# Two graph layers with edge aggregation, layer normalisation and residual node updates

A Trainium2 kernel in raw Bass, and a series of changes to it. Each change is traced through the code, then its result is given.

The kernel processes 206250 edges on 6250 nodes in 202 groups of 1024 edges, the last one padded, eight chunks of 128 per group, and `edge_pass` is its main loop. For each group the sync engine loads records and keys, the vector engine builds comparison matrices such as `same`, and the scalar engine prepares each chunk's payload in `pay`. The tensor engine multiplies `same` with the payload into rotating PSUM banks, the scalar engine copies the sums to `sums`, and the GpSimd queue scatters them with accumulate into four tables. Most per-group buffers have two halves indexed by `h`, and counting semaphores such as `paid`, `summed`, `staged`, `added` and `group_done` order the engines. The other functions compute degrees, dense products, normalisation and table folding around these passes.

## The inputs

The reference program's inputs, by name, type and shape:

~~~text
x: float32 [6250, 128]
src: int32 [206250]
dst: int32 [206250]
edge_attr_128: float32 [206250, 128]
edge_weight: float32 [206250]
L0_gnn_kernel: float32 [128, 128]
L0_gnn_bias: float32 [128]
L1_gnn_W_fwd: float32 [256, 128]
L1_gnn_b_fwd: float32 [128]
L1_gnn_W_back: float32 [256, 128]
L1_gnn_b_back: float32 [128]
L1_gnn_gamma: float32 [128]
L1_gnn_beta: float32 [128]
~~~

## The kernel

This version passes the check below. Parts that the changes do not touch are left out, as marked.

~~~python
from contextlib import ExitStack
import numpy as np
import concourse.bass as bass
from concourse import mybir
F32 = mybir.dt.float32
BF16 = mybir.dt.bfloat16
I16 = mybir.dt.int16
I32 = mybir.dt.int32
ALU = mybir.AluOpType
ACT = mybir.ActivationFunctionType
AX_X = mybir.AxisListType.X
N = 6250
E = 206250
F = 128
P = 128
NP, NT = 125, 50
J = 8
GE = P * J
NG = 2 * -(-E // (2 * GE))
EP = NG * GE
FULL = E // GE
EC = EP // P
ROWFULL, ROWTAIL = divmod(E, EC)
TAILP, TAILJ = divmod(E - FULL * GE, J)
PADKEY = N
SPARE = N + 1
ROWS = 6400
REC = 4
K = 4
LN_EPS = 1e-5
AGG_EPS = 1e-7
SLOPE = 0.01
WJ = 2 * J
SLOTS = 64
STEP = 4
NEAR = 16 * -(-(E // STEP + 1) // 16)
TILES = ROWS // P
HI = -(-N // P)
SUPER = TILES // 2
PAIRS = P
HH = 2 * HI
ROUND = 12582912.0
NODE_CUTS = (slice(0, 120), slice(120, NP))
EDGE_CUTS = (slice(0, 112), slice(112, ROWFULL))
def semaphores(nc, ctx, prefix):
    taken = []
    def sem(name):
        taken.append(nc.alloc_semaphore(prefix + name))
        return taken[-1]
    def clear():
        nc.clear_and_free_semaphores(taken)
        nc.all_engine_barrier()
    ctx.callback(clear)
    return sem
class Net:
    pass
def setup_and_degrees(nc, d):
    with ExitStack() as ctx:
        sb = lambda name, shape, dt=F32: ctx.enter_context(nc.sbuf_tensor(name, shape, dt))
        sem = semaphores(nc, ctx, "setup_")
        CUT = 10
# ... lines 62 to 109 left out
        AT, THEN = 20, 36
        SECTIONS = ((1, AT, "offsets"), (AT, THEN, "deviations"), (THEN, NG // 4, None))
        block = ctx.enter_context(nc.Block())
        @block.sync
        def _(sp):
# ... lines 115 to 139 left out
            sp.dma_start(groups(d.dst_offset), rel16[:]).then_inc(stored, 16)
            sp.dma_start(d.rec.rearrange("g p r -> p g r"), rec[:].rearrange("p g r j -> p g (r j)")).then_inc(stored, 16)
            sp.wait_ge(g_ready, 1)
            for cut in NODE_CUTS:
# ... lines 144 to 147 left out
        def _(pool):
            nc.gpsimd.memset(d.ident[:], 0.0).then_inc(ident_ready, 1)
            nc.gpsimd.memset(d.ones[:], 1.0).then_inc(iota_ready, 1)
            nc.gpsimd.iota(iota_i[:], pattern=[[1, P]], base=0, channel_multiplier=0).then_inc(iota_ready, 1)
            nc.gpsimd.iota(d.part_i[:], pattern=[[0, J]], base=0, channel_multiplier=1).then_inc(iota_ready, 1)
            pool.wait_ge(ident_ready, 1)
            nc.gpsimd.affine_select(out=d.ident[:], in_=d.ident[:], compare_op=ALU.not_equal, fill=1.0, base=0,
# ... lines 155 to 161 left out
        def _(act):
            act.wait_ge(x_in, 32)
            for t in range(NT):
                if t >= 2:
                    act.wait_ge(sums_ready, t - 1)
                nc.scalar.activation(scratch[:, t % 2, :], x[:, t, :], ACT.Copy, accum_out=stat[:, 0, t:t + 1]).then_inc(sums_ready, 1)
            act.wait_ge(mean_ready, 1)
            for t in range(NT):
                act.wait_ge(sums_ready, NT + t - 1)
                nc.scalar.activation(scratch[:, t % 2, :], x[:, t, :], ACT.Square, bias=stat[:, 0, t:t + 1], accum_out=stat[:, 1, t:t + 1]).then_inc(sums_ready, 1)
            act.wait_ge(var_ready, 1)
            nc.scalar.activation(stat[:, 2, :], stat[:, 1, :], ACT.Sqrt).then_inc(std_ready, 1)
# ... lines 174 to 179 left out
        def _(dve):
            count = [0]
            def link(ins):
                count[0] += 1
                ins.then_inc(done, 1)
                dve.wait_ge(done, count[0])
# ... lines 186 to 213 left out
            nc.vector.tensor_copy(w_parts[:, 2, :, :], twice(row_f[:]))
            nc.vector.tensor_copy(numbers[:], d.iota[:]).then_inc(parts_ready, 1)
            dve.wait_ge(parts_ready, 1)
            def offsets():
                dve.wait_ge(base_ready, 1)
                link(nc.vector.tensor_copy(base_b[:], spread[:, 0:NG]))
                nc.vector.tensor_copy(d.base_i[:], base_b[0:1, :])
                nc.vector.tensor_tensor(rel_f, dst_f, base_b[:].unsqueeze(2).to_broadcast([P, NG, J]), ALU.subtract).then_inc(rec_ready, 1)
                dve.wait_ge(rec_ready, 1)
                nc.vector.tensor_copy(rel16[:], rel_f).then_inc(rec_ready, 1)
# ... lines 224 to 228 left out
                dve.wait_ge(sums_ready, NT)
                nc.vector.tensor_scalar(stat[:, 0, :], stat[:, 0, :], -1.0 / F, None, ALU.mult).then_inc(mean_ready, 1)
            def deviations():
                dve.wait_ge(wide_summed, 1)
                nc.vector.tensor_scalar(d.windowed[:], spread[0:1, 256:257], 0.5, None, ALU.is_lt)
                dve.wait_ge(sums_ready, 2 * NT)
                nc.vector.tensor_scalar(stat[:, 1, :], stat[:, 1, :], 1.0 / F, LN_EPS, ALU.mult, ALU.add).then_inc(var_ready, 1)
                dve.wait_ge(std_ready, 1)
                link(nc.vector.reciprocal(stat[:, 1, :], stat[:, 2, :]))
                nc.vector.tensor_tensor(stat[:, 0, :], stat[:, 0, :], stat[:, 1, :], ALU.mult).then_inc(scale_ready, 1)
            def one_hots(i, h):
                n = 2 * i + h
                pair = lambda t, width: t[:, bass.ds(WJ * n, WJ), :].unsqueeze(2).to_broadcast([P, WJ, width // 2, 2])
                counted = lambda width: numbers[:, 0:width].rearrange("p (c two) -> p c two", two=2).unsqueeze(1).to_broadcast([P, WJ, width // 2, 2])
                for m, cols in enumerate((col_w[:, h, :, 3, :], col_hot[:, h, :, :])):
                    nc.vector.tensor_tensor(in_twos(cols), counted(NT), pair(col_of[:, m, :, :], NT), ALU.is_equal).then_inc(step, 1)
                    nc.vector.tensor_tensor(in_twos(row_hot[:, h, m, :, :]), counted(P), pair(row_of[:, m, :, :], P), ALU.is_equal)
                dve.wait_ge(step, 2 * n + 1)
                for part in range(3):
                    last = nc.vector.tensor_tensor(in_twos(col_w[:, h, :, part, :]), in_twos(col_w[:, h, :, 3, :]), pair(w_parts[:, part, :, :], NT), ALU.mult)
                last.then_inc(hot_ready, 1)
# ... lines 250 to 268 left out
            link(nc.vector.tensor_scalar(has_edge[:], deg[:], 0.0, None, ALU.is_gt))
            nc.vector.tensor_scalar(deg[:], deg[:], 1e-30, None, ALU.max).then_inc(var_ready, 1)
            dve.wait_ge(std_ready, 2)
            link(nc.vector.reciprocal(stat[:, 0, :], stat[:, 2, :]))
            link(nc.vector.tensor_tensor(d.dinv[:], stat[:, 0, :], has_edge[:], ALU.mult))
            dve.wait_ge(normed, NT)
            nc.vector.tensor_tensor(x[:], x[:], d.dinv[:].unsqueeze(2).to_broadcast([NP, NT, F]), ALU.mult).then_inc(g_ready, 1)
        @block.tensor
        def _(pe):
            def offsets():
                pe.wait_ge(rec_in, 16 * 3)
                pe.wait_ge(iota_ready, 3)
                nc.tensor.matmul(spread[:, 0:NG], d.ones[0:1, :], dst_f[0:1, :, 0], start=True, stop=True).then_inc(base_ready, 1)
                pe.wait_ge(wide_ready, 1)
                nc.tensor.matmul(spread[0:1, 256:257], wide[:, 2:3], d.ones[:, 0:1], start=True, stop=True).then_inc(wide_summed, 1)
            def chunks(i, h, first, last):
                pe.wait_ge(hot_ready, 2 * i + h + 1)
                for j in range(WJ):
                    ends = dict(start=first and j == 0, stop=last and j == WJ - 1)
                    nc.tensor.matmul(hist[:, 0:4 * NT], row_hot[:, h, 0, j, :], col_w[:, h, j, :, :].rearrange("p s n -> p (s n)"), **ends)
                    done_with = nc.tensor.matmul(hist_dst[:, 0:NT], row_hot[:, h, 1, j, :], col_hot[:, h, j, :], **ends)
                done_with.then_inc(hist_ready if last else hot_used, 1)
# ... lines 291 to 299 left out
def edge_pass(nc, d, name, rows_from, row_at, key_row, tables, weighted=False, attr=False, window_sums=False):
# ... lines 301 to 303 left out
    with ExitStack() as ctx:
        sb = lambda nm, shape, dt=F32: ctx.enter_context(nc.sbuf_tensor(f"{name}_{nm}", shape, dt))
        sem = semaphores(nc, ctx, name + "_")
        rec = sb("rec", [P, 2, REC, J])
        key_b = sb("key_b", [P, 2, P, J], I16)
        same = sb("same", [P, 2, J, P])
        earlier = sb("earlier", [P, J, P])
        before = sb("before", [P, J])
        to_f = sb("to_f", [P, J])
        to_i = sb("to_i", [P, 2, J], I32)
        pay = sb("pay", [P, 2, J, F])
        sums = sb("sums", [P, 2, J, width])
        if not windowed:
            at_i = sb("at_i", [P, 2, J], I32)
            rows = sb("rows", [P, 2, J, F])
        if attr:
            attrs = sb("attrs", [P, 2, J, F])
        if windowed:
            rel_b = sb("rel_b", [P, 2, P, J], BF16)
            window = sb("window", [P, 2, F])
            spread_hot = sb("spread_hot", [P, 2, J, P])
            sum_hot = sb("sum_hot", [P, 2, J, P])
        B = 4
        bank, row_bank, win_bank = d.bank[0:B], d.bank[4:6], d.bank[6:8]
        rec_in = [sem(f"rec_in{h}") for h in range(2)]
        key_in = [sem(f"key_in{h}") for h in range(2)]
        at_in = [sem(f"at_in{h}") for h in range(2)]
        attr_in = [sem(f"attr_in{h}") for h in range(2)]
        tail_in = sem("tail_in")
        rel_in = [sem(f"rel_in{h}") for h in range(2)]
        window_in = [sem(f"window_in{h}") for h in range(2)]
        rows_in = [[sem(f"rows_in{h}_{j}") for j in range(J)] for h in range(2)] if not windowed else None
        spread_ready, same_ready, sum_ready = sem("spread_ready"), sem("same_ready"), sem("sum_ready")
        step, to_ready = sem("step"), sem("to_ready")
        row_ready = sem("row_ready")
        paid = sem("paid")
        summed = sem("summed")
        group_done = sem("group_done")
        window_added = sem("window_added")
        staged = sem("staged")
        turns, load_turns = sem("turns"), sem("load_turns")
        added = [sem(f"added{k}") for k in range(K)]
        per_table = J // K
        LAST = NG // 2 - 1
        block = ctx.enter_context(nc.Block())
        def loop(eng, half):
            half(0, 0, True)
            half(0, 1, True)
            with eng.Fori(1, LAST) as i:
                half(i, 0, False)
                half(i, 1, False)
            half(LAST, 0, False)
            half(LAST, 1, False)
        def group_at(g):
            return slice(g * GE, (g + 1) * GE) if isinstance(g, int) else bass.ds(g * GE, GE)
        @block.sync
        def _(sp):
            def half(i, h, first):
                g = 2 * i + h
                if not first:
                    sp.wait_ge(to_ready, g - 1)
                    sp.sem_inc(load_turns, 1)
                    sp.wait_ge(paid, J * (g - 1))
                    sp.sem_inc(load_turns, 1)
                everywhere = lambda a: a[group_at(g)].rearrange("(o e) -> o e", o=1).to_broadcast([P, GE])
                flat = lambda t: t[:, h, :, :].rearrange("p q j -> p (q j)")
                sp.dma_start(rec[:, h, :, :].rearrange("p r j -> p (r j)"),
                             d.rec[bass.ds(g, 1), :, :].rearrange("o p r -> (o p) r")).then_inc(rec_in[h], 16)
                if windowed:
                    sp.dma_start(flat(rel_b), everywhere(d.dst_offset)).then_inc(rel_in[h], 16)
                sp.dma_start(flat(key_b), everywhere(key_lin)).then_inc(key_in[h], 16)
                if not first:
                    sp.wait_ge(group_done, g - 1)
                    sp.sem_inc(load_turns, 1)
                if windowed:
                    base = sp.value_load(d.base_i[0:1, bass.ds(g, 1)], min_val=0, max_val=N)
                    sp.dma_start(window[:, h, :], rows_from[bass.ds(base, P), :]).then_inc(window_in[h], 16)
                if not windowed:
                    sp.dma_start(at_i[:, h, :], row_at[group_at(g)].rearrange("(p j) -> p j", j=J)).then_inc(at_in[h], 16)
                if attr and not (isinstance(g, int) and g == FULL):
                    sp.dma_start(flat(attrs), d.edge_attr[group_at(g), :].rearrange("(p j) f -> p (j f)", j=J)).then_inc(attr_in[h], 16)
                if attr and isinstance(g, int) and g == FULL:
                    at = g * GE + TAILP * J
                    sp.dma_start(flat(attrs[0:TAILP]), d.edge_attr[g * GE:at, :].rearrange("(p j) f -> p (j f)", j=J)).then_inc(attr_in[h], 16)
                    sp.dma_start(attrs[TAILP:TAILP + 1, h, 0:TAILJ, :].rearrange("p j f -> p (j f)"),
                                 d.edge_attr[at:E, :].rearrange("(p j) f -> p (j f)", p=1)).then_inc(tail_in, 16)
            loop(sp, half)
        @block.gpsimd
        def _(pool):
            def gather(i, h, j, first):
                g = 2 * i + h
                if windowed:
                    return
                if j == 0:
                    pool.wait_ge(at_in[h], 16 * (i + 1))
                    if not first:
                        pool.wait_ge(group_done, g - 1)
                        pool.wait_ge(paid, J * (g - 1))
                    pool.sem_inc(turns, 1)
                nc.gpsimd.indirect_dma_start(
                    out=rows[:, h, j, :], out_offset=None, in_=rows_from,
                    in_offset=bass.IndirectOffsetOnAxis(ap=at_i[:, h, j:j + 1], axis=0)).then_inc(rows_in[h][j], 16)
            def scatter(i, h, j, first):
                g = 2 * i + h
                if j == 0:
                    pool.wait_ge(to_ready, g + 1)
                pool.wait_ge(staged, J * g + j + 1)
                if not (first and h == 0 and j < K):
                    pool.wait_ge(added[j % K], 16 * (per_table * g + j // K))
                pool.sem_inc(turns, 1)
                nc.gpsimd.indirect_dma_start(
                    out=tables[j % K], out_offset=bass.IndirectOffsetOnAxis(ap=to_i[:, h, j:j + 1], axis=0),
                    in_=sums[:, h, j, :], in_offset=None, compute_op=ALU.add).then_inc(added[j % K], 16)
            for j in range(J):
                gather(0, 0, j, True)
            for j in range(J):
                gather(0, 1, j, True)
                scatter(0, 0, j, True)
            with pool.Fori(1, NG // 2) as i:
                for j in range(J):
                    gather(i, 0, j, False)
                    scatter(i - 1, 1, j, False)
                for j in range(J):
                    gather(i, 1, j, False)
                    scatter(i, 0, j, False)
            for j in range(J):
                scatter(LAST, 1, j, False)
            for k in range(K):
                pool.wait_ge(added[k], 16 * per_table * NG)
        @block.vector
        def _(dve):
            def add_window(g, h):
                dve.wait_ge(group_done, g + 1)
                base = dve.value_load(d.base_i[0:1, bass.ds(g, 1)], min_val=0, max_val=N)
                if not isinstance(g, int) or g > 0:
                    dve.wait_ge(window_added, g)
                at = bass.ds(base, P)
                nc.vector.tensor_tensor(d.attr_sums[:, at], d.attr_sums[:, at], win_bank[h][:, 0:P], ALU.add).then_inc(window_added, 1)
            def half(i, h, first):
                g = 2 * i + h
                dve.wait_ge(rec_in[h], 16 * (i + 1))
                if not first:
                    dve.wait_ge(group_done, g - 1)
                per_edge = lambda r: rec[:, h, r, :].unsqueeze(2).to_broadcast([P, J, P])
                by_chunk = lambda t: t[:, h, :, :].rearrange("p q j -> p j q")
                if windowed:
                    dve.wait_ge(rel_in[h], 16 * (i + 1))
                    nc.vector.tensor_scalar(spread_hot[:, h, :, :], by_chunk(rel_b), d.part[:, 0:1], None, ALU.is_equal).then_inc(spread_ready, 1)
                dve.wait_ge(key_in[h], 16 * (i + 1))
                nc.vector.tensor_tensor(same[:, h, :, :], by_chunk(key_b), per_edge(key_row), ALU.is_equal).then_inc(same_ready, 1)
                if windowed:
                    nc.vector.tensor_tensor(sum_hot[:, h, :, :], d.iota[:].unsqueeze(1).to_broadcast([P, J, P]), per_edge(2),
                                            ALU.is_equal).then_inc(sum_ready, 1)
                dve.wait_ge(same_ready, g + 1)
                nc.vector.tensor_tensor(earlier[:], same[:, h, :, :], d.before_me[:].unsqueeze(1).to_broadcast([P, J, P]), ALU.mult).then_inc(step, 1)
                nc.vector.tensor_tensor(to_f[:], d.spare[:], rec[:, h, key_row, :], ALU.subtract)
                dve.wait_ge(step, 5 * g + 1)
                nc.vector.reduce_sum(before[:], earlier[:], AX_X).then_inc(step, 1)
                dve.wait_ge(step, 5 * g + 2)
                nc.vector.tensor_scalar(before[:], before[:], 0.0, None, ALU.is_gt).then_inc(step, 1)
                dve.wait_ge(step, 5 * g + 3)
                nc.vector.tensor_tensor(to_f[:], to_f[:], before[:], ALU.mult).then_inc(step, 1)
                dve.wait_ge(step, 5 * g + 4)
                nc.vector.tensor_tensor(to_f[:], to_f[:], rec[:, h, key_row, :], ALU.add).then_inc(step, 1)
                dve.wait_ge(step, 5 * g + 5)
                if not first:
                    for k in range(K):
                        dve.wait_ge(added[k], 16 * per_table * (g - 1))
                nc.vector.tensor_copy(to_i[:, h, :], to_f[:]).then_inc(to_ready, 1)
                dve.wait_ge(to_ready, g + 1)
                if windowed and not (first and h == 0):
                    add_window(g - 1, 1 - h)
            loop(dve, half)
            if windowed:
                add_window(NG - 1, 1)
        @block.tensor
        def _(pe):
            def half(i, h, first):
                g = 2 * i + h
                def spread(j):
                    if not windowed or j >= J:
                        return
                    if not (first and h == 0 and j < 2):
                        pe.wait_ge(paid, J * g + j - 1)
                    nc.tensor.matmul(row_bank[j % 2][:, 0:F], spread_hot[:, h, j, :], window[:, h, :], start=True, stop=True).then_inc(row_ready, 1)
                if windowed:
                    pe.wait_ge(spread_ready, g + 1)
                    pe.wait_ge(window_in[h], 16 * (i + 1))
                spread(0)
                spread(1)
                pe.wait_ge(same_ready, g + 1)
                if windowed:
                    pe.wait_ge(sum_ready, g + 1)
                    if not first:
                        pe.wait_ge(window_added, g - 1)
                if attr:
                    pe.wait_ge(attr_in[h], 16 * (i + 1))
                    if isinstance(i, int) and g == FULL:
                        pe.wait_ge(tail_in, 16)
                for j in range(J):
                    ends = dict(start=(j == 0), stop=(j == J - 1))
                    if window_sums:
                        nc.tensor.matmul(win_bank[h][:, 0:P], attrs[:, h, j, :], sum_hot[:, h, j, :], **ends)
                    pe.wait_ge(paid, J * g + j + 1)
                    if not (first and h == 0 and j < B):
                        pe.wait_ge(staged, J * g + j + 1 - B)
                    last = nc.tensor.matmul(bank[j % B][:, 0:F], same[:, h, j, :], pay[:, h, j, :], start=True, stop=True)
                    if attr:
                        last = nc.tensor.matmul(bank[j % B][:, F:2 * F], same[:, h, j, :], attrs[:, h, j, :], start=True, stop=True)
                    last.then_inc(summed, 1)
                    spread(j + 2)
                pe.wait_ge(summed, J * (g + 1))
                pe.sem_inc(group_done, 1)
            loop(pe, half)
        @block.scalar
        def _(act):
            def half(i, h, first):
                g = 2 * i + h
                def make_pay(j):
                    if j >= J:
                        return
                    if j == 0:
                        act.wait_ge(rec_in[h], 16 * (i + 1))
                        if not first:
                            act.wait_ge(group_done, g - 1)
                    if windowed:
                        act.wait_ge(row_ready, J * g + j + 1)
                        row = row_bank[j % 2][:, 0:F]
                    else:
                        act.wait_ge(rows_in[h][j], 16 * (i + 1))
                        row = rows[:, h, j, :]
                    if weighted:
                        nc.scalar.activation(pay[:, h, j, :], row, ACT.Copy, scale=rec[:, h, 3, j:j + 1]).then_inc(paid, 1)
                    else:
                        nc.scalar.copy(pay[:, h, j, :], row).then_inc(paid, 1)
                make_pay(0)
                for j in range(J):
                    make_pay(j + 1)
                    act.wait_ge(summed, J * g + j + 1)
                    if not first:
                        act.wait_ge(added[j % K], 16 * (per_table * (g - 2) + j // K + 1))
                    nc.scalar.copy(sums[:, h, j, :], bank[j % B][:, 0:width]).then_inc(staged, 1)
            loop(act, half)
def gcn_nodes(nc, d):
    with ExitStack() as ctx:
        sb = lambda name, shape, dt=F32: ctx.enter_context(nc.sbuf_tensor("n1_" + name, shape, dt))
        sem = semaphores(nc, ctx, "n1_")
        HT = NT // 2
        PB = 3
        acc = sb("acc", [NP, NT, F])
        part = sb("part", [NP, PB, HT, F])
        x = sb("x", [NP, NT, F])
        scaled = sb("scaled", [NP, 2, F])
        accT = sb("accT", [F, 2, NP])
        squares = sb("squares", [NP, 2, F])
        w = sb("w", [F, F])
        bias = sb("bias", [NP, F])
        stat = sb("stat", [NP, 3, NT])
        EC = E // NP
        one = sb("one", [NP, EC])
        next_one = sb("next_one", [NP, EC])
        cnt_tp = sb("cnt_tp", [TILES, P])
        cnt_pt = sb("cnt_pt", [P, TILES])
# ... lines 567 to 598 left out
        def _(sp):
            def load_part(n):
                r, k = divmod(n, K)
                if n >= PB:
                    sp.wait_ge(part_used, n - PB + 1)
                for cut in NODE_CUTS:
                    sp.dma_start(part[cut, n % PB, :, :], half(nodes(d.tab_gcn[k]), r)[cut, :, 0:F]).then_inc(part_in[n % PB], 16)
            sp.dma_start(d.count_dst.rearrange("(p t) -> p t", p=NP), d.cnt_dst[:]).then_inc(cnt_stored, 16)
            for at, t in ((0, one), (1, next_one)):
                for cut in NODE_CUTS:
                    sp.dma_start(t[cut, :], d.dst_f[at:at + E].rearrange("(p c) -> p c", p=NP)[cut, :]).then_inc(dst_in, 16)
            for cut in NODE_CUTS:
                sp.dma_start(half(acc, 0)[cut], half(nodes(d.g), 0)[cut]).then_inc(acc_in[0], 16)
# ... lines 612 to 620 left out
            sp.dma_start(w[:], d.kernel).then_inc(w_in, 16)
            sp.dma_start(bias[:], d.bias.rearrange("(o f) -> o f", o=1).to_broadcast([NP, F])).then_inc(w_in, 16)
            for cut in NODE_CUTS:
                sp.dma_start(x[cut], nodes(d.x)[cut]).then_inc(x_in, 16)
# ... lines 625 to 638 left out
        def _(pool):
            pool.wait_ge(row_ready, 1)
            pool.sem_inc(turns, 1)
            for t in range(TILES):
                nc.gpsimd.indirect_dma_start(
                    out=near[:, t, :], out_offset=None, in_=d.near,
                    in_offset=bass.IndirectOffsetOnAxis(ap=near_row_i[:, t:t + 1], axis=0)).then_inc(near_in, 16)
        @block.vector
        def _(dve):
            count = [0]
            def link(ins):
                count[0] += 1
                ins.then_inc(done, 1)
                dve.wait_ge(done, count[0])
            def starts():
# ... lines 654 to 661 left out
                link(nc.vector.reduce_sum(tile_cnt[:], cnt_tp[:], AX_X))
                nc.vector.tensor_copy(tile_cnt_b[:], tile_cnt[:].to_broadcast([TILES, P])).then_inc(cnt_ready, 1)
                dve.wait_ge(cnt_turned, 1)
                nc.vector.tensor_copy(cnt_pt[:], cnt_turn).then_inc(cnt_copied, 1)
# ... lines 666 to 695 left out
            def add_up(r):
                dve.wait_ge(acc_in[r], 32)
                for n in range(r * K, (r + 1) * K):
                    dve.wait_ge(part_in[n % PB], 32 * (n // PB + 1))
                    nc.vector.tensor_tensor(half(acc, r), half(acc, r), part[:, n % PB, :, :], ALU.add).then_inc(part_used, 1)
                    dve.wait_ge(part_used, n + 1)
            def products(r):
                for t in range(r * HT, (r + 1) * HT):
                    dve.wait_ge(prod_ready, t + 1)
                    nc.vector.scalar_tensor_tensor(scaled[:, t % 2, :], prod[t % 2][0:NP, 0:F], d.dinv[:, t:t + 1], bias[:],
                                                   ALU.mult, ALU.add).then_inc(prod_used, 1)
                    dve.wait_ge(prod_used, t + 1)
                    nc.vector.scalar_tensor_tensor(x[:, t, :], scaled[:, t % 2, :], 0.0, x[:, t, :], ALU.max, ALU.add,
                                                   accum_out=stat[:, 0, t:t + 1]).then_inc(x1_ready, 1)
                dve.wait_ge(x1_ready, HT * (r + 1))
                here = slice(r * HT, (r + 1) * HT)
                nc.vector.tensor_scalar(stat[:, 0, here], stat[:, 0, here], -1.0 / F, None, ALU.mult).then_inc(mean_ready, 1)
            starts()
            add_up(0)
# ... lines 715 to 720 left out
            dve.wait_ge(squared, NT)
            nc.vector.tensor_scalar(stat[:, 1, :], stat[:, 1, :], 1.0 / F, LN_EPS, ALU.mult, ALU.add).then_inc(var_ready, 1)
            dve.wait_ge(std_ready, 1)
            link(nc.vector.reciprocal(stat[:, 1, :], stat[:, 2, :]))
            dve.wait_ge(mean_ready, 2)
            nc.vector.tensor_tensor(stat[:, 0, :], stat[:, 0, :], stat[:, 1, :], ALU.mult).then_inc(scale_ready, 1)
        @block.tensor
        def _(pe):
# ... lines 729 to 731 left out
            nc.tensor.matmul(start_bank, after_me[:], cnt_pt[:], start=True, stop=False)
            nc.tensor.matmul(start_bank, tile_cnt_b[:], after_me[0:TILES, 0:TILES], start=False, stop=True).then_inc(start_ready, 1)
            pe.wait_ge(bad_ready, 1)
            nc.tensor.matmul(bad_sum, bad[:, 0:1], d.ones[:, 0:1], start=True, stop=True).then_inc(bad_summed, 1)
            def turn(t):
                if t >= 2:
                    pe.wait_ge(accT_ready, t - 1)
                nc.tensor.transpose(turned_at(t), acc[:, t, :], d.ident[0:NP, 0:NP]).then_inc(turn_ready, 1)
            def tiles(r):
                pe.wait_ge(part_used, K * (r + 1))
                turn(r * HT)
                for t in range(r * HT, (r + 1) * HT):
                    if t + 1 < (r + 1) * HT:
                        turn(t + 1)
                    if t >= 2:
                        pe.wait_ge(prod_used, t - 1)
                    pe.wait_ge(accT_ready, t + 1)
                    nc.tensor.matmul(prod[t % 2][0:NP, 0:F], accT[:, t % 2, :], w[:], start=True, stop=True).then_inc(prod_ready, 1)
            pe.wait_ge(w_in, 32)
            tiles(0)
# ... lines 752 to 762 left out
        def _(act):
            def turns_of(r):
                for t in range(r * HT, (r + 1) * HT):
                    act.wait_ge(turn_ready, t + 1)
                    if t >= 2:
                        act.wait_ge(prod_ready, t - 1)
                    nc.scalar.copy(accT[:, t % 2, :], turned_at(t)).then_inc(accT_ready, 1)
            def square(r):
                act.wait_ge(mean_ready, r + 1)
                for t in range(r * HT, (r + 1) * HT):
                    if t >= 2:
                        act.wait_ge(squared, t - 1)
                    nc.scalar.activation(squares[:, t % 2, :], x[:, t, :], ACT.Square, bias=stat[:, 0, t:t + 1],
                                         accum_out=stat[:, 1, t:t + 1]).then_inc(squared, 1)
            turns_of(0)
            for n, (t0, t1) in enumerate(batches):
                for m, kept in enumerate((d.lo, d.hi)):
                    act.wait_ge(places_turned, 2 * n + m + 1)
                    nc.scalar.copy(kept[:, t0:t1, :].rearrange("p t q -> p (t q)"), place_bank[2 * m + n % 2][:, 0:(t1 - t0) * P]).then_inc(places_copied, 1)
            square(0)
            turns_of(1)
# ... lines 784 to 789 left out
def dense_sums(nc, d):
    with ExitStack() as ctx:
        sb = lambda nm, shape, dt=F32: ctx.enter_context(nc.sbuf_tensor("ds_" + nm, shape, dt))
        sem = semaphores(nc, ctx, "ds_")
        QN = WJ
        GOES = PAIRS // QN
        PB = 4
        BATCHES = PAIRS // PB
        PER_GO = QN // PB
        HB = 4
        BLOCKS = -(-HI // HB)
        CHUNK = 10
        CHUNKS = TILES // CHUNK
        POOL_CHUNKS = 2
# ... lines 804 to 815 left out
        B = len(pair_bank)
# ... lines 817 to 830 left out
        FIRST_GO = {1: 2, 2: 3, 4: 4, 5: 5, 6: 6, 8: 7}
        AHEAD_GO = {10: 0, 11: 1}
        wide = lambda b: min(HB, HI - b * HB)
        def cut_chunk(eng, ops, c, link):
            tiles = slice(c * CHUNK, (c + 1) * CHUNK)
            h1 = src_sums[:, c * CHUNK * F:(c + 1) * CHUNK * F].rearrange("p (t f) -> p t f", f=F)
            eng.wait_ge(h1_in[c], 16)
            link(ops.tensor_copy(parts[:, tiles, 0, :], h1))
            link(ops.tensor_tensor(h1, h1, parts[:, tiles, 0, :], ALU.subtract))
            link(ops.tensor_copy(parts[:, tiles, 1, :], h1))
            ops.tensor_tensor(parts[:, tiles, 2, :], h1, parts[:, tiles, 1, :], ALU.subtract).then_inc(parts_ready[c], 1)
            eng.wait_ge(parts_ready[c], 1)
            ops.memset(src_sums[:, c * CHUNK * F:(c + 1) * CHUNK * F], 0.0).then_inc(src_zeroed, 1)
        def loop(eng, pair_of_tiles, head=1, peeled=0):
            for i in range(head):
                pair_of_tiles(i, 0, i == 0, False)
                pair_of_tiles(i, 1, i == 0, False)
            last = SUPER // 2 - peeled
            with eng.Fori(head, last) as i:
                pair_of_tiles(i, 0, False, False)
                pair_of_tiles(i, 1, False, False)
            for i in range(last, SUPER // 2):
                pair_of_tiles(i, 0, False, False)
                pair_of_tiles(i, 1, False, False)
            pair_of_tiles(SUPER // 2, 0, False, True)
# ... lines 856 to 884 left out
            def link(ins):
                count[0] += 1
                ins.then_inc(cut, 1)
                pool.wait_ge(cut, count[0])
# ... lines 889 to 908 left out
        def _(dve):
            count = [0]
            def link(ins):
                count[0] += 1
                ins.then_inc(done, 1)
                dve.wait_ge(done, count[0])
            def one_hots(t, odd, go, first=False):
# ... lines 916 to 925 left out
                nc.vector.tensor_tensor(in_twos(lo_hot[:, go % 2, :, :]), counted(P), per_place(0, P), ALU.is_equal)
                nc.vector.tensor_tensor(in_twos(hi_hot[:, go % 2, :, :]), counted(HH), per_place(1, HH), ALU.is_equal).then_inc(hot_ready, 1)
            nc.vector.tensor_copy(ident_b[:], d.ident[:]).then_inc(ready, 1)
            link(nc.vector.tensor_copy(numbers[:], d.iota[:]))
# ... lines 930 to 1014 left out
        def _(act):
            def keep_counts(t, h, batch, first=False):
                if batch == 0 and not first:
                    act.wait_ge(back_ready, BLOCKS * (t - 1))
                act.wait_ge(pair_ready, BATCHES * t + batch + 1)
                to = counts[:, h, :, :, :].rearrange("p t b q -> p (t b) q")[:, :, batch * PB:(batch + 1) * PB]
                nc.scalar.copy(to, pair_bank[batch % B][:, 0:PB * HH].rearrange("p (c k) -> p k c", c=PB)).then_inc(pair_copied, 1)
            for batch in range(BATCHES):
                keep_counts(0, 0, batch, first=True)
            def copies(i, h, first, last):
                t = 2 * i + h
                def keep_turned(b):
                    if b >= BLOCKS:
                        return
                    u, v = BLOCKS * t + b, (BLOCKS * h + b) % 2
                    act.wait_ge(turn_ready, u + 1)
                    if not (first and h == 0 and b < 2):
                        act.wait_ge(back_ready, u - 1)
                    n = wide(b) * P
                    nc.scalar.copy(turned[:, v, :, 0:n], turn_bank[v].rearrange("p (b q) -> p b q", b=2)[:, :, 0:n]).then_inc(turn_copied, 1)
                keep_turned(0)
                for b in range(BLOCKS):
# ... lines 1037 to 1041 left out
                if not first:
                    act.wait_ge(row_stored[h], 16 * i)
                nc.scalar.copy(row_stage[:, h, :], row_bank[:, 0:2 * P]).then_inc(row_copied, 1)
            loop(act, copies)
def clear_tables(nc, tables):
    with ExitStack() as ctx:
        sem = semaphores(nc, ctx, "clear_")
        zeroed, cleared = sem("zeroed"), sem("cleared")
        CUT = 5
        zeros = ctx.enter_context(nc.sbuf_tensor("clear_zeros", [P, ROWS // P // CUT * 2 * F], F32))
        block = ctx.enter_context(nc.Block())
        @block.gpsimd
        def _(pool):
            nc.gpsimd.memset(zeros[:], 0.0).then_inc(zeroed, 1)
        @block.sync
        def _(sp):
            sp.wait_ge(zeroed, 1)
            for t in tables:
                view = t.rearrange("(p q r) c -> p q (r c)", p=P, q=CUT)
                for q in range(CUT):
                    sp.dma_start(view[:, q, :], zeros[:, 0:view.shape[2]]).then_inc(cleared, 16)
            sp.wait_ge(cleared, 16 * CUT * len(tables))
def turn_tables(nc, d, name, tables, outs):
    with ExitStack() as ctx:
        sb = lambda nm, shape, dt=F32: ctx.enter_context(nc.sbuf_tensor(f"{name}_{nm}", shape, dt))
        sem = semaphores(nc, ctx, name + "_")
        M = len(outs)
# ... lines 1069 to 1077 left out
            def block_of_rows(b):
                at = bass.ds(b * P, P)
                for k in range(K):
                    sp.dma_start(part[:, k, :], tables[k][at, 0:M * F]).then_inc(loaded, 16)
                sp.wait_ge(folded, M * (b + 1))
                sp.sem_inc(store_turns, 1)
                for m, out in enumerate(outs):
                    sp.dma_start(out[:, at], stage[:, m, :]).then_inc(stored, 16)
# ... lines 1086 to 1090 left out
        def _(dve):
            with dve.Fori(0, ROWS // P) as b:
                dve.wait_ge(loaded, 16 * K * (b + 1))
                nc.vector.reduce_sum(total[:], part[:].rearrange("p k f -> p f k"), AX_X).then_inc(added, 1)
        @block.tensor
        def _(pe):
            with pe.Fori(0, ROWS // P) as b:
                pe.wait_ge(added, b + 1)
                for m in range(M):
                    last = nc.tensor.transpose(turn[m][:, 0:P], total[:, m * F:(m + 1) * F], d.ident[:])
                last.then_inc(turned, 1)
        @block.scalar
        def _(act):
            def keep(b, first):
                act.wait_ge(turned, b + 1)
                if not first:
                    act.wait_ge(stored, 16 * M * b)
                for m in range(M):
                    nc.scalar.copy(stage[:, m, :], turn[m][:, 0:P]).then_inc(folded, 1)
            keep(0, True)
            with act.Fori(1, ROWS // P) as b:
                keep(b, False)
# ... lines 1113 to 1132 left out
        def _(dve):
            dve.wait_ge(acc_in, 32)
            for k in range(1, K):
                for h in range(2):
                    dve.wait_ge(part_in[h], 16 * k)
                    if k >= 2:
                        dve.wait_ge(part_used, 2 * (k - 2) + h + 1)
                    nc.vector.tensor_tensor(d.src_attr_half(h), d.src_attr_half(h), d.part_half(h), ALU.add).then_inc(part_used, 1)
def last_nodes(nc, d):
    with ExitStack() as ctx:
        sb = lambda name, shape, dt=F32: ctx.enter_context(nc.sbuf_tensor("n2_" + name, shape, dt))
# ... lines 1144 to 1157 left out
        B = len(prod)
        HT = NT // 2
        SKEW = HT + 4
# ... lines 1161 to 1187 left out
        def _(pool):
            pool.wait_ge(w_in, 16 * 8)
            pool.wait_ge(x1_in, 32)
            nc.gpsimd.tensor_tensor(x1[:], x1[:], per_feature[:, 3, :].unsqueeze(1).to_broadcast([NP, NT, F]), ALU.add).then_inc(beta_added, 1)
# ... lines 1192 to 1194 left out
            def link(ins):
                count[0] += 1
                ins.then_inc(done, 1)
                dve.wait_ge(done, count[0])
# ... lines 1199 to 1201 left out
            def add_biases(t):
                dve.wait_ge(prod_ready, t + 1)
                nc.vector.scalar_tensor_tensor(biased[:, t % 2, :], per_feature[:, 0, :], d.cnt_src[:, t:t + 1], prod[t % B][0:NP, 0:F],
                                               ALU.mult, ALU.add).then_inc(prod_used, 1)
# ... lines 1206 to 1240 left out
            def turn(t):
                if t >= NT:
                    return
                if t >= 2:
                    pe.wait_ge(turn_copied, t - 1)
                nc.tensor.transpose(turned[t % 2][:, 0:NP], d.src_attr[:, t, :], d.ident[0:NP, 0:NP]).then_inc(turn_ready, 1)
# ... lines 1247 to 1262 left out
            def square(t):
                act.wait_ge(mean_ready, t // HT + 1)
                if t >= 2:
                    act.wait_ge(squared, t - 1)
                nc.scalar.activation(squares[:, t % 2, :], agg[:, t, :], ACT.Square, bias=stat[:, 0, t:t + 1],
                                     accum_out=stat[:, 1, t:t + 1]).then_inc(squared, 1)
# ... lines 1269 to 1282 left out
def program(nc, d):
    dram = lambda name, shape, dt=F32: nc.dram_tensor(name, shape, dt).ap()
# ... lines 1285 to 1296 left out
    with ExitStack() as ctx:
        sb = lambda name, shape, dt=F32: ctx.enter_context(nc.sbuf_tensor(name, shape, dt))
# ... lines 1299 to 1313 left out
        d.bank = [ctx.enter_context(nc.psum_tensor(f"bank{b}", [P, 512], F32)) for b in range(8)]
        with nc.sbuf_tensor("attr_sums", [F, ROWS], F32) as d.attr_sums:
# ... lines 1316 to 1322 left out
        with ExitStack() as inner:
            wide = lambda name, shape: inner.enter_context(nc.sbuf_tensor(name, shape, F32))
# ... lines 1325 to 1327 left out
            HT = NT // 2
# ... lines 1329 to 1342 left out
INPUTS = {"x": "x", "src": "src", "dst": "dst", "edge_attr_128": "edge_attr", "edge_weight": "w", "L0_gnn_kernel": "kernel",
          "L0_gnn_bias": "bias", "L1_gnn_W_fwd": "w_fwd", "L1_gnn_b_fwd": "b_fwd", "L1_gnn_W_back": "w_back",
          "L1_gnn_b_back": "b_back", "L1_gnn_gamma": "gamma", "L1_gnn_beta": "beta"}
def kernel(**inputs):
# ... lines 1347 to 1351 left out
    for name, short in INPUTS.items():
        a = np.ascontiguousarray(inputs[name])
        arrays[f"in_{name}"] = a
        d.__dict__[short] = nc.dram_tensor(f"in_{name}", a.shape, mybir.dt.from_np(a.dtype), kind="ExternalInput").ap()
    d.out = nc.dram_tensor("out", (N, F), F32, kind="ExternalOutput").ap()
# ... lines 1357 to 1359 left out
~~~

## The check

Each version is built for the chip and then run in the instruction-level simulator with its race detector on. The run must end, and the outputs must be finite and agree with the reference within bounds. A version can fail by a data race (a PSUM bank conflict among them), a semaphore race, a deadlock, NaN or inf, wrong values, a read of memory that it has not written, or a refusal by the build. The simulator fills memory that was never written with NaN and refuses most reads of bytes that still belong to an earlier tile.

## Change 1, to the kernel above

~~~diff
--- before.py
+++ after.py
@@ -448,7 +448,7 @@
                 by_chunk = lambda t: t[:, h, :, :].rearrange("p q j -> p j q")
                 if windowed:
                     dve.wait_ge(rel_in[h], 16 * (i + 1))
-                    nc.vector.tensor_scalar(spread_hot[:, h, :, :], by_chunk(rel_b), d.part[:, 0:1], None, ALU.is_equal).then_inc(spread_ready, 1)
+                    nc.vector.tensor_tensor(spread_hot[:, h, :, :], by_chunk(rel_b), d.part[:, 0:1].unsqueeze(2).to_broadcast([P, J, P]), ALU.is_equal).then_inc(spread_ready, 1)
                 dve.wait_ge(key_in[h], 16 * (i + 1))
                 nc.vector.tensor_tensor(same[:, h, :, :], by_chunk(key_b), per_edge(key_row), ALU.is_equal).then_inc(same_ready, 1)
                 if windowed:
~~~

The change builds `spread_hot` with a `tensor_tensor` comparison of `rel_b` against a broadcast view of `d.part`, in place of a `tensor_scalar` that took `d.part[:, 0:1]` as its scalar. Two things are to be checked: whether the view `d.part[:, 0:1].unsqueeze(2).to_broadcast([P, J, P])` supplies each partition's own value at every position, and whether `tensor_tensor` compares the BF16 `rel_b` exactly with that operand.

`d.part[:, 0:1]` holds one value per partition. `.unsqueeze(2)` makes it [P, 1, 1], and `.to_broadcast([P, J, P])` repeats it 8 times and then 128 times with step 0, while dim 0 still steps one row. Partition p therefore meets its own value at all 1024 positions. `by_chunk(rel_b)` and `spread_hot[:, h, :, :]` are [P, J, P] too, so the three shapes agree.

VectorE computes in fp32. The Trainium skill, "DVE: scalar operands, raw-bit mode, write accounting and state across instructions", states that a pointer scalar is converted to fp32 on load exactly as a stream element of its dtype is. The old scalar and the new second stream thus supply the same number, and a BF16 element widens to fp32 without loss, so `ALU.is_equal` decides alike.

Both inputs cover all 128 partitions and start in the same quadrant. The instruction still follows `dve.wait_ge(rel_in[h], 16 * (i + 1))` and still raises `spread_ready` once per group, as `pe.wait_ge(spread_ready, g + 1)` counts.

Verdict: it passes the check.

Result: the version passed the check.

## Change 2, to the kernel above

~~~diff
--- before.py
+++ after.py
@@ -323,8 +323,10 @@
             window = sb("window", [P, 2, F])
             spread_hot = sb("spread_hot", [P, 2, J, P])
             sum_hot = sb("sum_hot", [P, 2, J, P])
-        B = 4
+        B = 2
+        PAIR = J // 2
         bank, row_bank, win_bank = d.bank[0:B], d.bank[4:6], d.bank[6:8]
+        iota_ps, before_me_ps = d.bank[2][:, 0:P], d.bank[2][:, P:2 * P]
         rec_in = [sem(f"rec_in{h}") for h in range(2)]
         key_in = [sem(f"key_in{h}") for h in range(2)]
         at_in = [sem(f"at_in{h}") for h in range(2)]
~~~

The change cuts the rotation of matmul output banks in `edge_pass` from four to two and defines `PAIR`, `iota_ps` and `before_me_ps`, the last two as views of `d.bank[2]`. Two things are to be checked: whether the `staged` wait keeps each matmul off `bank[j % B]` until its earlier sums are copied, and whether the waits on `paid`, `summed` and `staged` can always be met with two banks.

Call chunk j of group g number n = 8g + j. Its matmul writes `bank[j % B]`, which with B = 2 is bank n mod 2, so the bank's previous user is chunk n - 2. `pe.wait_ge(staged, J * g + j + 1 - B)` asks for n - 1 copies. ScalarE's queue is strict FIFO and each copy raises `staged` once, so the copy of n - 2 is among them: chunk 8 waits for 7, which covers chunk 6. Only chunks 0 and 1 skip the wait, and they have no earlier user in the pass.

The scalar engine issues pay 0, pay 1, copy 0, pay 2, copy 1 and so on, and starts the next group's pays after copy 7. Copy n - 2 thus always precedes pay n. Once `paid` reaches n + 1, the `staged` threshold needs nothing further to be issued. Copy n waits only for matmul n through `summed`, besides older scatters, and `spread(j + 2)` waits for `paid` n + 1, already passed. No circle forms. Nothing uses `PAIR`, `iota_ps` or `before_me_ps`.

Verdict: it passes the check.

Result: the version passed the check.

## Change 3, to the kernel above

~~~diff
--- before.py
+++ after.py
@@ -324,7 +324,9 @@
             spread_hot = sb("spread_hot", [P, 2, J, P])
             sum_hot = sb("sum_hot", [P, 2, J, P])
         B = 4
+        PAIR = J // 2
         bank, row_bank, win_bank = d.bank[0:B], d.bank[4:6], d.bank[6:8]
+        iota_ps, before_me_ps = win_bank[0][:, P:2 * P], win_bank[1][:, P:2 * P]
         rec_in = [sem(f"rec_in{h}") for h in range(2)]
         key_in = [sem(f"key_in{h}") for h in range(2)]
         at_in = [sem(f"at_in{h}") for h in range(2)]
@@ -334,7 +336,7 @@
         window_in = [sem(f"window_in{h}") for h in range(2)]
         rows_in = [[sem(f"rows_in{h}_{j}") for j in range(J)] for h in range(2)] if not windowed else None
         spread_ready, same_ready, sum_ready = sem("spread_ready"), sem("same_ready"), sem("sum_ready")
-        step, to_ready = sem("step"), sem("to_ready")
+        step, to_ready, consts = sem("step"), sem("to_ready"), sem("consts")
         row_ready = sem("row_ready")
         paid = sem("paid")
         summed = sem("summed")
@@ -539,10 +541,13 @@
                 make_pay(0)
                 for j in range(J):
                     make_pay(j + 1)
+                    if j % 2 == 0:
+                        continue
                     act.wait_ge(summed, J * g + j + 1)
                     if not first:
-                        act.wait_ge(added[j % K], 16 * (per_table * (g - 2) + j // K + 1))
-                    nc.scalar.copy(sums[:, h, j, :], bank[j % B][:, 0:width]).then_inc(staged, 1)
+                        for k in (j % K - 1, j % K):
+                            act.wait_ge(added[k], 16 * (per_table * (g - 2) + j // K + 1))
+                    nc.scalar.copy(sums[:, h, j - 1:j + 1, :].rearrange("p j f -> p (j f)"), bank[j // 2][:, 0:2 * width]).then_inc(staged, 1)
             loop(act, half)
 def gcn_nodes(nc, d):
     with ExitStack() as ctx:
~~~

The change makes the scalar engine copy sums for two chunks at once from `bank[j // 2]`, raising `staged` once per copy, and adds `PAIR`, `consts` and two PSUM views. Two things are to be checked: whether `bank[j // 2][:, 0:2 * width]` holds the sums of chunks `j - 1` and `j`, and whether `staged` reaches the counts that `scatter` and the tensor engine wait for.

The tensor engine's lines still write `bank[j % B][:, 0:F]`, and `F:2 * F` when `attr` is set, with B = 4. These are the `width` columns of one chunk, so chunk 0 lies in `bank[0]` and chunk 1 in `bank[1]`. The first copy comes at j = 1 in group 0, waits for `summed` 2, and reads `bank[0][:, 0:2 * width]`. The next matmul into `bank[0]` is chunk 4, which writes `0:width` again and waits for `staged` 1, raised by this very copy. So nothing in the pass writes columns `width:2 * width` of `bank[0]`, and the copy reads memory that the pass has not filled.

`staged` now rises four times per group. Chunk 7 of group 0 waits for 7 + 1 - 4 = 4, but the copies at j = 1, 3 and 5 give 3. The fourth, at j = 7, waits for `summed` 8, which chunk 7 must raise. That circle is a second fault. It closes only after chunk 6, so the bad read after chunk 1 is met first.

Verdict: it reads memory that it has not written, or goes out of bounds.

Result: the version read memory that it had not written, or went out of bounds.

~~~text
RuntimeError: Attempt to read data for psum tensor bank0 (id: 1) accessed memory that's partially uninitialized
~~~

## Change 4, to the kernel above

~~~diff
--- before.py
+++ after.py
@@ -457,15 +457,13 @@
                 dve.wait_ge(same_ready, g + 1)
                 nc.vector.tensor_tensor(earlier[:], same[:, h, :, :], d.before_me[:].unsqueeze(1).to_broadcast([P, J, P]), ALU.mult).then_inc(step, 1)
                 nc.vector.tensor_tensor(to_f[:], d.spare[:], rec[:, h, key_row, :], ALU.subtract)
-                dve.wait_ge(step, 5 * g + 1)
+                dve.wait_ge(step, 4 * g + 1)
                 nc.vector.reduce_sum(before[:], earlier[:], AX_X).then_inc(step, 1)
-                dve.wait_ge(step, 5 * g + 2)
-                nc.vector.tensor_scalar(before[:], before[:], 0.0, None, ALU.is_gt).then_inc(step, 1)
-                dve.wait_ge(step, 5 * g + 3)
-                nc.vector.tensor_tensor(to_f[:], to_f[:], before[:], ALU.mult).then_inc(step, 1)
-                dve.wait_ge(step, 5 * g + 4)
+                dve.wait_ge(step, 4 * g + 2)
+                nc.vector.scalar_tensor_tensor(to_f[:], before[:], 0.0, to_f[:], ALU.is_gt, ALU.mult).then_inc(step, 1)
+                dve.wait_ge(step, 4 * g + 3)
                 nc.vector.tensor_tensor(to_f[:], to_f[:], rec[:, h, key_row, :], ALU.add).then_inc(step, 1)
-                dve.wait_ge(step, 5 * g + 5)
+                dve.wait_ge(step, 4 * g + 4)
                 if not first:
                     for k in range(K):
                         dve.wait_ge(added[k], 16 * per_table * (g - 1))
~~~

The change fuses the comparison of `before` with zero and the multiplication into `to_f` into one `scalar_tensor_tensor`, and counts four `step` increments per group. Two things are to be checked: whether the subtraction into `to_f`, which raises no semaphore, has finished before the fused instruction reads it, and whether every `step` threshold matches the increments made by that point in each group.

The vector engine issues the multiplication into `earlier`, the subtraction into `to_f`, then `reduce_sum`, then the fused instruction. Before the last stands `dve.wait_ge(step, 4 * g + 2)`, met when `reduce_sum` has finished. The Trainium skill, "VectorE: DVE Perf Modes", says that the drain after an instruction does not by itself make its result safe for the next one to read, but that a semaphore or one intervening instruction removes the stale read. `reduce_sum` stands between the subtraction and the fused read, and its completion is awaited, so `to_f` is final.

Four instructions per group raise `step`: the one into `earlier`, `reduce_sum`, the fused one and the final addition. After g whole groups the count is 4g, and the thresholds 4g + 1 to 4g + 4 each follow exactly one increment. No other printed line of the pass waits on `step`.

The fused form computes (`before` > 0.0) times `to_f`, as the two instructions did, and updates `to_f` in place with identical patterns. The next group's subtraction comes after `dve.wait_ge(to_ready, g + 1)`, so `to_f` has been read by then.

Verdict: it passes the check.

Result: the version passed the check.

## Change 5, on top of change 4

~~~diff
--- before.py
+++ after.py
@@ -324,6 +324,7 @@
             spread_hot = sb("spread_hot", [P, 2, J, P])
             sum_hot = sb("sum_hot", [P, 2, J, P])
         B = 4
+        PAIR = J // 2
         bank, row_bank, win_bank = d.bank[0:B], d.bank[4:6], d.bank[6:8]
         rec_in = [sem(f"rec_in{h}") for h in range(2)]
         key_in = [sem(f"key_in{h}") for h in range(2)]
@@ -407,10 +408,12 @@
                 g = 2 * i + h
                 if j == 0:
                     pool.wait_ge(to_ready, g + 1)
-                pool.wait_ge(staged, J * g + j + 1)
-                if not (first and h == 0 and j < K):
-                    pool.wait_ge(added[j % K], 16 * (per_table * g + j // K))
-                pool.sem_inc(turns, 1)
+                if j % 2 == 0:
+                    pool.wait_ge(staged, PAIR * g + j // 2 + 1)
+                    for k in (j % K, j % K + 1):
+                        if not (first and h == 0 and j < K):
+                            pool.wait_ge(added[k], 16 * (per_table * g + j // K))
+                    pool.sem_inc(turns, 1)
                 nc.gpsimd.indirect_dma_start(
                     out=tables[j % K], out_offset=bass.IndirectOffsetOnAxis(ap=to_i[:, h, j:j + 1], axis=0),
                     in_=sums[:, h, j, :], in_offset=None, compute_op=ALU.add).then_inc(added[j % K], 16)
@@ -448,7 +451,7 @@
                 by_chunk = lambda t: t[:, h, :, :].rearrange("p q j -> p j q")
                 if windowed:
                     dve.wait_ge(rel_in[h], 16 * (i + 1))
-                    nc.vector.tensor_scalar(spread_hot[:, h, :, :], by_chunk(rel_b), d.part[:, 0:1], None, ALU.is_equal).then_inc(spread_ready, 1)
+                    nc.vector.tensor_tensor(spread_hot[:, h, :, :], by_chunk(rel_b), d.part[:, 0:1].unsqueeze(2).to_broadcast([P, J, P]), ALU.is_equal).then_inc(spread_ready, 1)
                 dve.wait_ge(key_in[h], 16 * (i + 1))
                 nc.vector.tensor_tensor(same[:, h, :, :], by_chunk(key_b), per_edge(key_row), ALU.is_equal).then_inc(same_ready, 1)
                 if windowed:
@@ -503,11 +506,12 @@
                     if window_sums:
                         nc.tensor.matmul(win_bank[h][:, 0:P], attrs[:, h, j, :], sum_hot[:, h, j, :], **ends)
                     pe.wait_ge(paid, J * g + j + 1)
-                    if not (first and h == 0 and j < B):
-                        pe.wait_ge(staged, J * g + j + 1 - B)
-                    last = nc.tensor.matmul(bank[j % B][:, 0:F], same[:, h, j, :], pay[:, h, j, :], start=True, stop=True)
+                    if j % 2 == 0 and not (first and h == 0):
+                        pe.wait_ge(staged, PAIR * (g - 1) + j // 2 + 1)
+                    at = j % 2 * width
+                    last = nc.tensor.matmul(bank[j // 2][:, at:at + F], same[:, h, j, :], pay[:, h, j, :], start=True, stop=True)
                     if attr:
-                        last = nc.tensor.matmul(bank[j % B][:, F:2 * F], same[:, h, j, :], attrs[:, h, j, :], start=True, stop=True)
+                        last = nc.tensor.matmul(bank[j // 2][:, at + F:at + 2 * F], same[:, h, j, :], attrs[:, h, j, :], start=True, stop=True)
                     last.then_inc(summed, 1)
                     spread(j + 2)
                 pe.wait_ge(summed, J * (g + 1))
@@ -537,10 +541,13 @@
                 make_pay(0)
                 for j in range(J):
                     make_pay(j + 1)
+                    if j % 2 == 0:
+                        continue
                     act.wait_ge(summed, J * g + j + 1)
                     if not first:
-                        act.wait_ge(added[j % K], 16 * (per_table * (g - 2) + j // K + 1))
-                    nc.scalar.copy(sums[:, h, j, :], bank[j % B][:, 0:width]).then_inc(staged, 1)
+                        for k in (j % K - 1, j % K):
+                            act.wait_ge(added[k], 16 * (per_table * (g - 2) + j // K + 1))
+                    nc.scalar.copy(sums[:, h, j - 1:j + 1, :].rearrange("p j f -> p (j f)"), bank[j // 2][:, 0:2 * width]).then_inc(staged, 1)
             loop(act, half)
 def gcn_nodes(nc, d):
     with ExitStack() as ctx:
~~~

The change stages sums two chunks per bank and per copy, has `scatter` wait once per pair, and builds `spread_hot` with `tensor_tensor`. Two things are to be checked: whether the `staged` counts keep matmuls off `bank[j // 2]` until its previous pair is copied, and whether the even-`j` waits in `scatter` cover the odd chunk's `sums` and its table's earlier `added` increments.

Chunks 2p and 2p + 1 write `bank[j // 2]` at columns 0 and `width`, which with `width` at most 256 fits the 512 columns. Each matmul has `start=True`, which clears status bits and not data, so the odd one leaves the even chunk's sums. The copy at odd j waits for `summed` `J * g + j + 1`, both chunks, and raises `staged` four times per group. Pair p of group g waits for 4(g - 1) + p + 1 copies, and the last of those is pair p of group g - 1, the bank's previous user. Group 0 has none.

In `scatter` an even j waits for `staged` `PAIR * g + j // 2 + 1`, the copy that fills both chunks of `sums`. It also waits for `added[j % K]` and `added[j % K + 1]`. With K = 4 the odd chunk has table `j % K + 1` and the same `j // K`, so 2g + `j // K` earlier scatters of 16 are right for both tables.

The copy waits on both tables' scatters of group g - 2 before overwriting `sums`. The `spread_hot` comparison uses each partition's own `d.part` value as before, now as a step-0 stream.

Verdict: it passes the check.

Result: the version passed the check.

## Change 6, on top of change 5

~~~diff
--- before.py
+++ after.py
@@ -323,9 +323,10 @@
             window = sb("window", [P, 2, F])
             spread_hot = sb("spread_hot", [P, 2, J, P])
             sum_hot = sb("sum_hot", [P, 2, J, P])
-        B = 4
+        B = 2
         PAIR = J // 2
         bank, row_bank, win_bank = d.bank[0:B], d.bank[4:6], d.bank[6:8]
+        iota_ps, before_me_ps = d.bank[2][:, 0:P], d.bank[2][:, P:2 * P]
         rec_in = [sem(f"rec_in{h}") for h in range(2)]
         key_in = [sem(f"key_in{h}") for h in range(2)]
         at_in = [sem(f"at_in{h}") for h in range(2)]
@@ -335,7 +336,7 @@
         window_in = [sem(f"window_in{h}") for h in range(2)]
         rows_in = [[sem(f"rows_in{h}_{j}") for j in range(J)] for h in range(2)] if not windowed else None
         spread_ready, same_ready, sum_ready = sem("spread_ready"), sem("same_ready"), sem("sum_ready")
-        step, to_ready = sem("step"), sem("to_ready")
+        step, to_ready, consts = sem("step"), sem("to_ready"), sem("consts")
         row_ready = sem("row_ready")
         paid = sem("paid")
         summed = sem("summed")
@@ -442,6 +443,9 @@
                     dve.wait_ge(window_added, g)
                 at = bass.ds(base, P)
                 nc.vector.tensor_tensor(d.attr_sums[:, at], d.attr_sums[:, at], win_bank[h][:, 0:P], ALU.add).then_inc(window_added, 1)
+            nc.vector.tensor_copy(iota_ps, d.iota[:]).then_inc(consts, 1)
+            nc.vector.tensor_copy(before_me_ps, d.before_me[:]).then_inc(consts, 1)
+            dve.wait_ge(consts, 2)
             def half(i, h, first):
                 g = 2 * i + h
                 dve.wait_ge(rec_in[h], 16 * (i + 1))
@@ -451,22 +455,24 @@
                 by_chunk = lambda t: t[:, h, :, :].rearrange("p q j -> p j q")
                 if windowed:
                     dve.wait_ge(rel_in[h], 16 * (i + 1))
-                    nc.vector.tensor_tensor(spread_hot[:, h, :, :], by_chunk(rel_b), d.part[:, 0:1].unsqueeze(2).to_broadcast([P, J, P]), ALU.is_equal).then_inc(spread_ready, 1)
+                    nc.vector.tensor_scalar(spread_hot[:, h, :, :], by_chunk(rel_b), d.part[:, 0:1], None, ALU.is_equal).then_inc(spread_ready, 1)
                 dve.wait_ge(key_in[h], 16 * (i + 1))
-                nc.vector.tensor_tensor(same[:, h, :, :], by_chunk(key_b), per_edge(key_row), ALU.is_equal).then_inc(same_ready, 1)
+                for j in range(J):
+                    last = nc.vector.tensor_scalar(same[:, h, j, :], key_b[:, h, :, j], rec[:, h, key_row, j:j + 1], None, ALU.is_equal)
+                last.then_inc(same_ready, 1)
                 if windowed:
-                    nc.vector.tensor_tensor(sum_hot[:, h, :, :], d.iota[:].unsqueeze(1).to_broadcast([P, J, P]), per_edge(2),
+                    nc.vector.tensor_tensor(sum_hot[:, h, :, :], iota_ps.unsqueeze(1).to_broadcast([P, J, P]), per_edge(2),
                                             ALU.is_equal).then_inc(sum_ready, 1)
-                dve.wait_ge(same_ready, g + 1)
-                nc.vector.tensor_tensor(earlier[:], same[:, h, :, :], d.before_me[:].unsqueeze(1).to_broadcast([P, J, P]), ALU.mult).then_inc(step, 1)
                 nc.vector.tensor_tensor(to_f[:], d.spare[:], rec[:, h, key_row, :], ALU.subtract)
-                dve.wait_ge(step, 4 * g + 1)
-                nc.vector.reduce_sum(before[:], earlier[:], AX_X).then_inc(step, 1)
-                dve.wait_ge(step, 4 * g + 2)
+                for j in range(J):
+                    last = nc.vector.scalar_tensor_tensor(earlier[:, j, :], key_b[:, h, :, j], rec[:, h, key_row, j:j + 1], before_me_ps,
+                                                          ALU.is_equal, ALU.mult, accum_out=before[:, j:j + 1])
+                last.then_inc(step, 1)
+                dve.wait_ge(step, 3 * g + 1)
                 nc.vector.scalar_tensor_tensor(to_f[:], before[:], 0.0, to_f[:], ALU.is_gt, ALU.mult).then_inc(step, 1)
-                dve.wait_ge(step, 4 * g + 3)
+                dve.wait_ge(step, 3 * g + 2)
                 nc.vector.tensor_tensor(to_f[:], to_f[:], rec[:, h, key_row, :], ALU.add).then_inc(step, 1)
-                dve.wait_ge(step, 4 * g + 4)
+                dve.wait_ge(step, 3 * g + 3)
                 if not first:
                     for k in range(K):
                         dve.wait_ge(added[k], 16 * per_table * (g - 1))
@@ -506,12 +512,12 @@
                     if window_sums:
                         nc.tensor.matmul(win_bank[h][:, 0:P], attrs[:, h, j, :], sum_hot[:, h, j, :], **ends)
                     pe.wait_ge(paid, J * g + j + 1)
-                    if j % 2 == 0 and not (first and h == 0):
-                        pe.wait_ge(staged, PAIR * (g - 1) + j // 2 + 1)
+                    if j % 2 == 0 and not (first and h == 0 and j // 2 < B):
+                        pe.wait_ge(staged, PAIR * g + j // 2 + 1 - B)
                     at = j % 2 * width
-                    last = nc.tensor.matmul(bank[j // 2][:, at:at + F], same[:, h, j, :], pay[:, h, j, :], start=True, stop=True)
+                    last = nc.tensor.matmul(bank[j // 2 % B][:, at:at + F], same[:, h, j, :], pay[:, h, j, :], start=True, stop=True)
                     if attr:
-                        last = nc.tensor.matmul(bank[j // 2][:, at + F:at + 2 * F], same[:, h, j, :], attrs[:, h, j, :], start=True, stop=True)
+                        last = nc.tensor.matmul(bank[j // 2 % B][:, at + F:at + 2 * F], same[:, h, j, :], attrs[:, h, j, :], start=True, stop=True)
                     last.then_inc(summed, 1)
                     spread(j + 2)
                 pe.wait_ge(summed, J * (g + 1))
@@ -541,13 +547,10 @@
                 make_pay(0)
                 for j in range(J):
                     make_pay(j + 1)
-                    if j % 2 == 0:
-                        continue
                     act.wait_ge(summed, J * g + j + 1)
                     if not first:
-                        for k in (j % K - 1, j % K):
-                            act.wait_ge(added[k], 16 * (per_table * (g - 2) + j // K + 1))
-                    nc.scalar.copy(sums[:, h, j - 1:j + 1, :].rearrange("p j f -> p (j f)"), bank[j // 2][:, 0:2 * width]).then_inc(staged, 1)
+                        act.wait_ge(added[j % K], 16 * (per_table * (g - 2) + j // K + 1))
+                    nc.scalar.copy(sums[:, h, j, :], bank[j % B][:, 0:width]).then_inc(staged, 1)
             loop(act, half)
 def gcn_nodes(nc, d):
     with ExitStack() as ctx:
~~~

The change holds `iota_ps` and `before_me_ps` in `d.bank[2]`, builds `same` and `before` chunk by chunk, rotates paired matmul outputs over two banks, and copies sums one chunk at a time. Two things are to be checked: whether `d.bank[2]` has no other writer while its constants are read, and whether the scalar copies' bank columns and `staged` counts agree with the matmuls and `scatter`.

With B = 2, `bank` is `d.bank[0:2]`, while `row_bank` and `win_bank` take 4 to 7. `d.bank[2]` is written only by the two `tensor_copy` instructions before `dve.wait_ge(consts, 2)`, and afterwards only the vector engine reads it. That place holds.

The matmuls of chunks 0 and 1 both go to `bank[0]`, at columns 0 and `width`. The scalar engine runs `make_pay(0)`, then `make_pay(1)`, which brings `paid` to 2, then waits for `summed` 1 and copies `bank[0][:, 0:width]`. Chunk 1 has an odd j, so it has no `staged` wait; it needs `paid` 2, raised by an instruction ahead of the copy on the scalar queue. After chunk 0 nothing orders the copy of `bank[0]` against chunk 1's writes to the same bank, and two engines use one bank in the same quadrants.

Further faults follow: the copy at j = 1 reads `bank[1]`, though chunk 1's sums are in `bank[0]`, and `staged` rises eight times per group where `scatter` counts four. The copy at j = 0 comes before both.

Verdict: it fails with a data race.

Result: the version failed with a data race.

~~~text
PsumBankConflict: PSUM bank conflict (core 0): Activation READ(bank0) and the earlier PE WRITE(bank0) both use PSUM bank 0, partitions 0-31, and nothing orders them: the earlier instruction is PE instruction #3243 and engine Activation is only synchronized with PE instructions through #3239. Two engines may not access one 2048-byte PSUM bank within the same 32-partition quadrant at the same time, reads included and whether or not their bytes overlap (here partitions 0-127 on PE and 0-127 on Activation): the bank is one single-ported RAM per partition and the hardware does not arbitrate. On trn2 the NEFF runs to completion and NRT reports TRAINIUM_NC_ERROR_TYPE_PSUM_COLLISION (NRT_EXEC_COMPLETED_WITH_ERR, code 1004), a colliding read can return corrupted data and a colliding Activation or DVE write is mostly dropped; measured for every pairing of a PE write, an Activation read or write and a DVE read or write in one block, clean across quadrants and across banks. Order the two with a semaphore wait, or put them on different banks. (neuron-cc's scheduler fences such pairs, in a pass concourse does not run; Tile serializes the accesses to each PSUM bank.)
[cut]
~~~
